# A change to a kernel

A Trainium2 kernel in raw Bass. Each change is traced through the code before it is run; then its result is given, and at the end why.

## The inputs

From the reference program:

~~~python
kernel_name = 'mk_hybrid_d2_jaxref_r8_63cb43'
~~~

The reference program's inputs, by name, type and shape:

~~~text
L0_attn_a_x: float32 [4, 256, 256]
L0_attn_a_Wq: float32 [256, 256]
L0_attn_a_bq: float32 [256]
L0_attn_a_Wk: float32 [256, 256]
L0_attn_a_bk: float32 [256]
L0_attn_a_Wv: float32 [256, 256]
L0_attn_a_bv: float32 [256]
L0_attn_a_Wo: float32 [256, 256]
L0_attn_a_bo: float32 [256]
L0_attn_b_Wq: float32 [256, 256]
L0_attn_b_bq: float32 [256]
L0_attn_b_Wk: float32 [16, 256]
L0_attn_b_bk: float32 [16]
L0_attn_b_Wv: float32 [16, 256]
L0_attn_b_bv: float32 [16]
L0_attn_b_Wo: float32 [256, 256]
L0_attn_b_bo: float32 [256]
L0_ffn_weight: float32 [256, 256]
L0_ffn_bias: float32 [256]
L0_ffn_ln_gamma: float32 [256]
L0_ffn_ln_beta: float32 [256]
L1_attn_a_Wq: float32 [256, 256]
L1_attn_a_Wkv: float32 [256, 64]
L1_attn_a_Wk: float32 [64, 256]
L1_attn_a_Wv: float32 [64, 256]
L1_attn_a_Wo: float32 [256, 256]
L1_attn_b_W_qkvz: float32 [256, 12288]
L1_attn_b_W_ba: float32 [256, 64]
L1_attn_b_conv_weight: float32 [8192, 4]
L1_attn_b_A_log: float32 [32]
L1_attn_b_dt_bias: float32 [32]
L1_attn_b_norm_weight: float32 [128]
L1_attn_b_W_out: float32 [4096, 256]
L1_ffn_gate_w: float32 [16, 256]
L1_ffn_w_gate: float32 [16, 256, 176]
L1_ffn_w_up: float32 [16, 256, 176]
L1_ffn_w_down: float32 [16, 176, 256]
L1_ffn_sw_gate: float32 [256, 352]
L1_ffn_sw_up: float32 [256, 352]
L1_ffn_sw_down: float32 [352, 256]
~~~

## The kernel

This version passes the check below. Parts that the changes do not touch are left out, as marked.

~~~python
from contextlib import ExitStack, contextmanager
import numpy as np
import concourse.bass as bass
from concourse import mybir
ALU = mybir.AluOpType
ACT = mybir.ActivationFunctionType
F32 = mybir.dt.float32
U32 = mybir.dt.uint32
I32 = mybir.dt.int32
AX = mybir.AxisListType.X
P = 128
SEQS, SEQ_LEN, DM = 4, 256, 256
TILES = SEQS * SEQ_LEN // P
HEADS, HD = 16, 16
EXPERTS, TOPK, CAP, INTER, SHARED = 16, 4, 128, 176, 352
CHUNK = 88
# ... lines 17 to 22 stand in the diff
        "ident": row == col,
        "incl": row <= col,
        "excl": row < col,
        "after": row > col,
        "ones": np.ones((P, P)),
        "block16": row // HD == col // HD,
        "head8": row // HD == np.arange(8)[None, :],
        "iota": np.broadcast_to(np.arange(EXPERTS), (P, EXPERTS)),
# ... lines 31 to 36 stand in the diff
        query = row + half * P
        seen = key[:, : (half + 1) * P]
        parts[f"strict{half}"] = np.where(seen < query, 0.0, NEG)
        window = (seen <= query) & ((query - seen < 128) | (seen < 16))
        parts[f"window{half}"] = np.where(window, 0.0, NEG)
    for level in range(FIRST_LEVEL, LEVELS):
        size = 1 << level
        pair = (row // (2 * size) == col // (2 * size)) & (row // size != col // size)
# ... lines 45 to 50 left out
    return np.concatenate([np.asarray(p, np.float32) for p in parts.values()], axis=1), at
# ... lines 52 to 67 left out
def stage(nc, *names):
    with ExitStack() as ctx:
        sems = [ctx.enter_context(nc.semaphore(n)) for n in names]
        with nc.Block() as block:
            yield (block, *sems)
        numbers = sorted(s.num for s in sems)
        start = 0
        for i, n in enumerate(numbers):
            if i + 1 == len(numbers) or numbers[i + 1] != n + 1:
                nc.sync.sem_clear(range(numbers[start], n + 1))
                start = i + 1
        nc.all_engine_barrier()
# ... lines 80 to 86 left out
class Chip:
    def __init__(self, nc, ctx, const_at, weight_at, row_at):
        def sb(name, shape):
            return ctx.enter_context(nc.sbuf_tensor(name, shape, F32))
        self.resid = sb("resid", [P, TILES, DM])
        self.normed = sb("normed", [P, TILES, DM])
        self.normed_t = sb("normed_t", [P, 2, TILES * P])
        self.ternary = sb("ternary", [P, 2, DM])
        self.consts = sb("consts", [P, max(b for _, b in const_at.values())])
        self.weights = sb("weights", [P, max(b for _, b in weight_at.values())])
        self.latent_up = sb("latent_up", [64, 2 * DM])
        self.rows = sb("rows", [1, max(b for _, b in row_at.values())])
# ... lines 99 to 109 stand in the diff
    def weight(self, name, halves=True):
        a, b = self.weight_at[name]
        w = self.weights[:, a:b]
        return w.rearrange("p (k n) -> p k n", k=2) if halves else w
    def row(self, name):
        a, b = self.row_at[name]
        return self.rows[0:1, a:b]
    def one_row(self):
        a, _ = self.const_at["ones"]
        return self.consts[0:1, a:a + P]
def spread(column, shape):
    return column.unsqueeze(column.ndim).to_broadcast(shape)
def rsqrt(dve, own, y, x, work):
    own(dve.tensor_scalar(work.bitcast(I32), x.bitcast(I32), 1, None, ALU.logical_shift_right))
    own(dve.tensor_scalar(y.bitcast(I32), work.bitcast(I32), -1.0, float(0x5F3759DF), ALU.mult, ALU.add))
    for _ in range(3):
# ... lines 126 to 157 stand in the diff
            return ctx.enter_context(nc.sbuf_tensor(f"tern_{name}_{c.part}", shape, F32))
        sums, scale, below = sb("abs_sums", [P, 1]), sb("tern_scale", [P, 1]), sb("below", [P, 2 * DM])
        w = c.weight("ffn_w", halves=False)
        flat = c.ternary[:, :, :].rearrange("p k n -> p (k n)")
        total = c.psum[:, 0, 0:1]
        with stage(nc, "own_dve", "sums_ready", "total_ready") as (block, own_dve, sums_ready, total_ready):
            @block.vector
            def _(dve):
                own = OwnResults(dve, own_dve)
                dve.wait_ge(c.background, c.background_total)
                dve.reduce_sum(sums[:, :], w, AX, apply_absolute_value=True).then_inc(sums_ready, 1)
                dve.wait_ge(total_ready, 1)
                own(dve.tensor_scalar(scale[:, :], total, 1.0 / (DM * DM), 1e-5, ALU.mult, ALU.add))
                own(dve.reciprocal(scale[:, :], scale[:, :]))
                own(dve.tensor_scalar(below[:, :], w, scale[:, 0:1], -0.5, ALU.mult, ALU.is_lt))
                own(dve.tensor_scalar(flat, w, scale[:, 0:1], 0.5, ALU.mult, ALU.is_gt))
                own(dve.tensor_tensor(flat, flat, below[:, :], ALU.subtract))
            @block.tensor
            def _(pe):
                pe.wait_ge(sums_ready, 1)
                pe.matmul(total, c.const("ones"), sums[:, :], start=True, stop=True).then_inc(total_ready, 1)
def normalise(nc, c, affine=False):
    with ExitStack() as ctx:
        def sb(name, shape):
            return ctx.enter_context(nc.sbuf_tensor(f"norm_{name}_{c.part}", shape, F32))
        stats, mean_var, rstd = sb("stats", [P, TILES, 6]), sb("mean_var", [P, TILES, 2]), sb("rstd", [P, TILES])
        var, work = sb("var_eps", [P, TILES]), sb("rsqrt_work", [P, TILES])
        with stage(nc, "own_dve", "tile_normed", "pair_turned", "all_copied") as (
                block, own_dve, tile_normed, pair_turned, all_copied):
# ... lines 187 to 207 left out
            def _(pe):
                for t in range(TILES):
                    pe.wait_ge(tile_normed, t + 1)
                    for k in range(2):
                        ins = pe.transpose(c.psum[:, 2 * (t // 4) + k, (t % 4) * P:(t % 4 + 1) * P],
                                           c.normed[:, t, k * P:(k + 1) * P], c.const("ident"))
                    ins.then_inc(pair_turned, 1)
            @block.scalar
            def _(act):
                for half in range(2):
                    act.wait_ge(pair_turned, 4 * half + 4)
                    for k in range(2):
                        dst = c.normed_t[:, k, half * 512:(half + 1) * 512]
                        src = c.psum[:, 2 * half + k, :]
                        if affine:
                            ins = act.activation(dst, src, ACT.Identity, scale=c.weight("gamma", False)[:, k:k + 1],
                                                 bias=c.weight("beta", False)[:, k:k + 1])
                        else:
                            ins = act.activation(dst, src, ACT.Copy)
                        ins.then_inc(all_copied, 1)
# ... lines 228 to 230 left out
        ins = pe.matmul(out, act_t[:, k, tile * P:(tile + 1) * P], w[:, k, :],
                        start=(k == 0), stop=(k == halves - 1 and bias is None))
    if bias is not None:
        ins = pe.matmul(out, one_row, bias, start=False, stop=True)
    return ins
def ternary_ffn(nc, c):
    with stage(nc, "tile_ready", "tile_added") as (block, tile_ready, tile_added):
        @block.tensor
        def _(pe):
            for t in range(TILES):
                token_major(pe, c.psum[:, t, 0:DM], c.normed_t, c.ternary, c.row("ffn_b"),
                            c.one_row(), t).then_inc(tile_ready, 1)
        @block.vector
        def _(dve):
            for t in range(TILES):
                dve.wait_ge(tile_ready, t + 1)
                dve.tensor_tensor(c.resid[:, t, :], c.psum[:, t, 0:DM], c.resid[:, t, :],
                                  ALU.add).then_inc(tile_added, 1)
def linear_attention(nc, c):
    with ExitStack() as ctx:
        def sb(name, shape):
            return ctx.enter_context(nc.sbuf_tensor(f"lin_{name}_{c.part}", shape, F32))
# ... lines 253 to 259 left out
        ps = c.psum
        with stage(nc, "own_dve", "q_ready", "k_ready", "v_ready", "q_copied", "k_copied", "v_copied",
# ... lines 262 to 332 left out
            def _(act):
                def copy_q(s):
# ... lines 335 to 337 left out
                    for half in range(2):
                        act.activation(q_t[:, s % 2, half, :], ps[:, 0, half * 256:(half + 1) * 256], ACT.Relu,
                                       bias=c.weight("a_bq", False)[:, half:half + 1]).then_inc(q_copied, 1)
                def copy_v(s):
# ... lines 342 to 344 left out
                    act.activation(v_one[:, s % 2, :, :, 0:128], ps[:, 2, :].rearrange("p (t h n) -> p t h n", t=2, h=2),
                                   ACT.Copy).then_inc(v_copied, 1)
                copy_q(0)
                act.wait_ge(own_dve, 1)
                copy_v(0)
                for s in range(SEQS):
# ... lines 351 to 355 left out
                    act.activation(out_t[:, :, :].rearrange("p h n -> p (h n)"), ps[:, 6, :],
                                   ACT.Copy).then_inc(turned_copied, 1)
# ... lines 358 to 360 left out
            def _(dve):
# ... lines 362 to 370 left out
                for s in range(SEQS):
# ... lines 372 to 404 left out
                    dve.tensor_tensor(c.resid[:, 2 * s:2 * s + 2, :], ps[:, 7, :].rearrange("p (t n) -> p t n", t=2),
                                      c.resid[:, 2 * s:2 * s + 2, :], ALU.add).then_inc(added, 1)
def softmax_attention(nc, c, kind):
# ... lines 408 to 410 left out
    DEPTH = 4
# ... lines 412 to 415 left out
    with ExitStack() as ctx:
        def sb(name, shape):
            return ctx.enter_context(nc.sbuf_tensor(f"soft_{name}_{c.part}", shape, F32))
# ... lines 419 to 423 left out
        top, shift, total, scale = (sb(n, [P, DEPTH, 8]) for n in ("top", "shift", "total", "scale"))
        out, out_t = sb("attn_out", [P, TILES, DM]), sb("attn_out_t", [P, 2, TILES * P])
        ps = c.psum
# ... lines 427 to 431 left out
        with stage(nc, "bank_ready", "act_copied", "dve_copied", "latent_ready", "latent_copied",
# ... lines 433 to 436 left out
            def _(pool):
                pool.wait_ge(act_copied, len(jobs))
                for g in range(2):
                    spread_keys(pool, g).then_inc(k_spread, 1)
# ... lines 441 to 474 left out
            def _(act):
                if latent:
                    for n in range(2):
                        act.wait_ge(latent_ready, n + 1)
                        act.activation(lat_t[:, n * 512:(n + 1) * 512], ps[0:64, 6 + n, :],
                                       ACT.Copy).then_inc(latent_copied, 1)
                for j, (dst, half, n) in enumerate(jobs):
                    act.wait_ge(bank_ready, j + 1)
                    to = (k_t if dst else q_t)[:, half, n * 512:(n + 1) * 512]
# ... lines 484 to 490 left out
            def _(dve):
                for t in range(0, TILES, 2):
                    dve.wait_ge(bank_ready, len(jobs) + t + 2)
                    dve.tensor_copy(v[:, t:t + 2, :], ps[:, 4 + (t // 2) % 2, :].rearrange("p (t n) -> p t n", t=2)
                                    ).then_inc(dve_copied, 1)
        with stage(nc, "own_dve", "own_act", "k_spread", "scores_ready", "masked_ready", "shift_ready",
# ... lines 497 to 500 left out
            def _(pool):
                for g in range(2, 2 * SEQS):
                    pool.wait_ge(scores_ready, 3 * (g - 1))
                    spread_keys(pool, g).then_inc(k_spread, 1)
# ... lines 505 to 545 left out
            def _(dve):
# ... lines 547 to 567 left out
                def scale_values(u):
# ... lines 569 to 573 left out
                    dve.tensor_tensor(out[:, 2 * s + tt, col:col + nh * HD].rearrange("p (h d) -> p h d", d=HD),
                                      ps[:, 6 + u % 2, 0:nh * HD].rearrange("p (h d) -> p h d", d=HD),
                                      spread(scale[:, u % DEPTH, 0:nh], [P, nh, HD]), ALU.mult).then_inc(values_scaled, 1)
# ... lines 577 to 584 left out
            def _(act):
                for u, (s, half, tt, h0, nh, nk) in enumerate(units):
                    act.wait_ge(shift_ready, u + 1)
                    if u >= 2:
                        act.wait_ge(probs_turned, u - 1)
                    if u >= DEPTH:
                        act.wait_ge(values_scaled, u - DEPTH + 1)
                    w = nk * P
                    for h in range(nh):
                        ins = act.activation(probs[:, u % 2, h * w:(h + 1) * w], masked[:, u % 2, h * w:(h + 1) * w],
                                             ACT.Exp, scale=0.25, bias=shift[:, u % DEPTH, h:h + 1],
                                             accum_out=total[:, u % DEPTH, h:h + 1])
                    ins.then_inc(probs_ready, 1)
        with stage(nc, "turned", "turned_copied", "proj_ready", "added") as (
                block, turned, turned_copied, proj_ready, added):
            @block.tensor
            def _(pe):
                for q in range(4):
                    half, n = divmod(q, 2)
                    for i in range(4):
                        t = 4 * n + i
                        ins = pe.transpose(ps[:, q, i * P:(i + 1) * P], out[:, t, half * P:(half + 1) * P],
                                           c.const("ident"))
                    ins.then_inc(turned, 1)
                pe.wait_ge(turned_copied, 4)
                for t in range(TILES):
                    token_major(pe, ps[:, 4 + t // 2, (t % 2) * DM:(t % 2 + 1) * DM], out_t, c.weight(kind + "_wo"),
                                None if latent else c.row("b_bo"), c.one_row(), t).then_inc(proj_ready, 1)
            @block.scalar
            def _(act):
                for q in range(4):
                    half, n = divmod(q, 2)
                    act.wait_ge(turned, q + 1)
                    act.activation(out_t[:, half, n * 512:(n + 1) * 512], ps[:, q, :], ACT.Copy).then_inc(turned_copied, 1)
            @block.vector
            def _(dve):
                for t in range(0, TILES, 2):
# ... lines 622 to 636 stand in the diff
            sp.dma_start(w_gu[:, e % DEEP, :, :], expert_gu[e].rearrange("(k p) n -> p k n", p=P)).then_inc(sem, 16)
            sp.dma_start(w_down[:, e % DEEP, :, :], expert_down[e].rearrange("(k p) n -> p k n", p=CHUNK)).then_inc(sem, 16)
        with ExitStack() as router:
            def rt(name, shape, dt=F32):
                return router.enter_context(nc.sbuf_tensor(f"moe_{name}_{c.part}", shape, dt))
            logits, stat = rt("logits", [P, TILES, EXPERTS]), rt("stat", [P, TILES])
            best, index = rt("best", [P, TILES, 8]), rt("index", [P, TILES, 8], U32)
# ... lines 644 to 651 stand in the diff
                        load_expert(sp, e, w_loaded)
                    sp.wait_ge(w_loaded, 32 * DEEP)
                @block.tensor
                def _(pe):
                    for t in range(TILES):
                        ins = token_major(pe, ps[:, 0, t * EXPERTS:(t + 1) * EXPERTS], c.normed_t,
                                          c.weight("gate_w"), None, None, t)
                    ins.then_inc(logits_ready, 1)
                    pe.wait_ge(picks_ready, 1)
                    flat = picks[:, :, :].rearrange("p t e -> p (t e)")
                    pe.matmul(ps[:, 1, 0:P], c.const("excl"), flat, start=True, stop=True)
                    pe.matmul(ps[:, 2, 0:P], c.const("ones"), flat, start=True, stop=True).then_inc(ranks_ready, 1)
                @block.scalar
# ... lines 665 to 670 stand in the diff
                    raw = ps[:, 0, 0:P].rearrange("p (t e) -> p t e", t=TILES)
                    full_shape = [P, TILES, EXPERTS]
                    dve.wait_ge(logits_ready, 1)
                    own(dve.reduce_max(stat[:, :], raw, AX))
                    dve.tensor_tensor(logits[:, :, :], raw, spread(stat[:, :], full_shape), ALU.subtract).then_inc(shifted, 1)
                    dve.wait_ge(exp_done, 1)
# ... lines 677 to 683 left out
                        ins = dve.max_index(index[:, t, :], best[:, t, :], logits[:, t, :])
                    own(ins)
                    own(dve.tensor_copy(index_f[:, :, :], index[:, :, :]))
                    own(dve.reduce_sum(stat[:, :], best[:, :, 0:TOPK], AX))
                    own(dve.tensor_scalar(stat[:, :], stat[:, :], 1e-20, None, ALU.add))
# ... lines 689 to 694 stand in the diff
                    own(dve.tensor_tensor(picks[:, :, :], picks[:, :, :], chosen[2][:, :, :], ALU.add))
                    dve.tensor_tensor(picks[:, :, :], picks[:, :, :], chosen[3][:, :, :], ALU.add).then_inc(picks_ready, 1)
                    own(dve.memset(before[:, 0, :], 0.0))
                    dve.wait_ge(ranks_ready, 1)
                    for t in range(1, TILES):
                        own(dve.tensor_tensor(before[:, t, :], ps[:, 2, (t - 1) * EXPERTS:t * EXPERTS],
                                              before[:, t - 1, :], ALU.add))
                    own(dve.tensor_tensor(before[:, :, :], ps[:, 1, 0:P].rearrange("p (t e) -> p t e", t=TILES),
                                          before[:, :, :], ALU.add))
                    for k in range(TOPK):
                        own(dve.tensor_tensor(held[:, :, :], chosen[k][:, :, :], before[:, :, :], ALU.mult))
                        own(dve.reduce_sum(rank[:, :], held[:, :, :], AX))
                        own(dve.tensor_scalar(full[:, :], rank[:, :], float(CAP), None, ALU.is_ge))
                        own(dve.scalar_tensor_tensor(out=spot[:, :], in0=index_f[:, :, k], scalar=float(CAP),
# ... lines 709 to 773 stand in the diff
                    e, w = j - TILES, width[j]
                    if j >= 2:
                        pe.wait_ge(mid_ready, j - 1)
                    if e >= 0:
                        pe.wait_ge(queue_copied, e + 1)
                        if e >= DEEP:
                            pe.wait_ge(w_loaded[e % DEEP], 32 * (e // DEEP))
# ... lines 781 to 795 left out
                def down(j):
# ... lines 797 to 800 left out
                    if e >= 2:
                        pe.wait_ge(out_copied, e - 1)
# ... lines 803 to 805 left out
                    ins.then_inc(down_ready, 1)
# ... lines 807 to 816 left out
            def _(act):
                for j in range(jobs + 3):
                    if TILES <= j + 1 < jobs:
                        e = j + 1 - TILES
                        act.wait_ge(queue_turned, e + 1)
                        if e >= 2:
                            act.wait_ge(gu_ready, TILES + e - 1)
                        act.activation(queue_t[:, e % 2, :, :].rearrange("p k n -> p (k n)"), ps[:, 7, 0:DM],
                                       ACT.Copy).then_inc(queue_copied, 1)
                    if j < jobs:
# ... lines 827 to 830 left out
                        act.activation(tanh[:, j % 2, 0:w], ps[:, 2 * (j % 2), 0:w], ACT.Tanh,
                                       scale=0.5).then_inc(tanh_ready, 1)
                    if 1 <= j <= jobs:
                        m = j - 1
                        act.wait_ge(mid_turned, m + 1)
                        if m >= 2:
                            act.wait_ge(down_ready, m - 1)
                        n = width[m] // CHUNK
                        act.activation(mid_t[:, m % 2, 0:n, :].rearrange("p i n -> p (i n)"), ps[0:CHUNK, 4, 0:n * P],
                                       ACT.Copy).then_inc(mid_copied, 1)
                    e = j - 3 - TILES
                    if e >= 0:
# ... lines 843 to 853 stand in the diff
                for j in range(jobs + 2):
                    if j < jobs:
                        w = width[j]
                        dve.wait_ge(tanh_ready, j + 1)
                        if j >= 2:
                            dve.wait_ge(mid_turned, j - 1)
                        own(dve.scalar_tensor_tensor(out=tanh[:, j % 2, 0:w], in0=tanh[:, j % 2, 0:w], scalar=1.0,
                                                     in1=ps[:, 2 * (j % 2), 0:w], op0=ALU.add, op1=ALU.mult))
                        dve.tensor_tensor(mid[:, j % 2, 0:w], ps[:, 2 * (j % 2) + 1, 0:w], tanh[:, j % 2, 0:w],
                                          ALU.mult).then_inc(mid_ready, 1)
                    if 2 <= j < TILES + 2:
                        t = j - 2
# ... lines 866 to 881 stand in the diff
        def sb(name, shape):
            return ctx.enter_context(nc.sbuf_tensor(f"gates_{name}_{c.part}", shape, F32))
        wide = [P, TILES, V_HEADS]
        beta, neg, u, s, s2, q, sp, g = (sb(n, wide) for n in ("g_beta", "g_neg", "g_u", "g_s", "g_s2", "g_q", "g_sp", "g_g"))
        upto, behind, rate = sb("g_upto", wide), sb("g_behind", wide), sb("g_rate", [P, V_HEADS])
        ps = c.psum
# ... lines 888 to 890 left out
        with stage(nc, "own_dve", "raw_ready", "args_ready", "exps_ready", "g_ready", "sums_ready", "sums_exp") as (
                block, own_dve, raw_ready, args_ready, exps_ready, g_ready, sums_ready, sums_exp):
            @block.tensor
            def _(pe):
                for t in range(TILES):
                    token_major(pe, ps[:, 0, t * 64:(t + 1) * 64], c.normed_t, c.weight("w_ba"), c.row("dt_bias"),
                                c.one_row(), t)
                pe.matmul(ps[:, 1, 0:V_HEADS], c.one_row(), c.row("a_log"), start=True, stop=True).then_inc(raw_ready, 1)
                pe.wait_ge(g_ready, 1)
                pe.matmul(ps[:, 2, 0:256], c.const("incl"), flat(g), start=True, stop=True)
                pe.matmul(ps[:, 3, 0:256], c.const("after"), flat(g), start=True, stop=True).then_inc(sums_ready, 1)
            @block.scalar
            def _(act):
                act.wait_ge(args_ready, 2)
                act.activation(beta[:, :, :], beta[:, :, :], ACT.Exp).then_inc(exps_ready, 1)
                act.activation(u[:, :, :], neg[:, :, :], ACT.Exp).then_inc(exps_ready, 1)
                act.activation(rate[:, :], ps[:, 1, 0:V_HEADS], ACT.Exp).then_inc(exps_ready, 1)
                act.wait_ge(sums_ready, 1)
                act.activation(flat(upto), ps[:, 2, 0:256], ACT.Exp).then_inc(sums_exp, 1)
                act.activation(flat(behind), ps[:, 3, 0:256], ACT.Exp).then_inc(sums_exp, 1)
# ... lines 911 to 940 left out
def gated_delta(nc, c, qkvz, conv, w_out, block_rows):
    BETA, G, UPTO, BEHIND = range(4)
    Q, K = 0, 1
    ident, incl, after = c.const("ident"), c.const("incl"), c.const("after")
    a, _ = c.const_at["incl"]
    causal = c.consts[:, a:a + 2 * P]
    ps = c.psum
# ... lines 948 to 966 left out
    with ExitStack() as ctx:
        def sb(name, shape):
            return ctx.enter_context(nc.sbuf_tensor(f"gd_{name}_{c.part}", shape, F32))
# ... lines 970 to 1010 left out
            def _(sp):
                load_qkv(sp, 0, first_loaded)
                load_taps(sp, 0, first_loaded)
                load_z(sp, 0, first_loaded)
                sp.wait_ge(first_loaded, 48)
            @block.vector
            def _(dve):
                dve.memset(raw[:, :, :, 0:TAPS - 1], 0.0).then_inc(cleared, 1)
                dve.memset(solved[:, :, :], 0.0).then_inc(cleared, 1)
                dve.memset(m[:, :, :, :], 0.0).then_inc(cleared, 1)
                dve.wait_ge(cleared, 3)
                diagonal = solved[:, :, :].rearrange("p c j -> p (c j)")[:, 0:BLOCK * BLOCK:BLOCK + 1]
                dve.memset(diagonal, 1.0).then_inc(cleared, 1)
        def step(head, front, back, tail):
            following = head + 1
            with stage(nc, "own_dve", "w_loaded", "wo_loaded", "gate_copied", "proj_ready", "raw_copied", "z_ready",
# ... lines 1027 to 1046 left out
                def _(sp):
                    if back:
                        for b in range(P // BLOCK):
                            rows = slice(b * BLOCK, (b + 1) * BLOCK)
                            sp.dma_start(block_rows[0, rows, :, :].rearrange("c j i -> j c i"),
                                         a_t[rows, :, :, rows].rearrange("j v t i -> j (v t) i")).then_inc(blocks_out, 16)
# ... lines 1053 to 1060 left out
                        for b in range(P // BLOCK):
                            rows = slice(b * BLOCK, (b + 1) * BLOCK)
# ... lines 1063 to 1082 left out
                    if n:
                        sp.wait_ge(w_loaded, 16 * n)
# ... lines 1085 to 1261 left out
                def _(act):
# ... lines 1263 to 1268 left out
                    def half_tanh(b):
# ... lines 1270 to 1272 left out
                        act.activation(fm[:, b, :], mixed[:, b % 2, :, :].rearrange("p s n -> p (s n)"), ACT.Tanh,
                                       scale=0.5).then_inc(conv_tanh_done, 1)
# ... lines 1275 to 1280 left out
                    def copy_m(level, g):
# ... lines 1282 to 1285 left out
                        act.activation(half_blocks(m[:, v, 4 * half:4 * half + 4, :], level, 0),
                                       half_blocks(four(g % 2), level, 0), ACT.Copy, scale=-1.0).then_inc(m_copied, 1)
# ... lines 1288 to 1297 left out
                    def copy_core(v):
# ... lines 1299 to 1301 left out
                        act.activation(core_t[:, v, :].rearrange("p (t n) -> p t n", n=P), two(2 * v), ACT.Copy,
                                       scale=c.weight("norm_w", False)[:, 0:1]).then_inc(core_copied, 1)
# ... lines 1304 to 1308 left out
                    if back:
                        for b in range(2):
                            act.activation(fm_back[:, b, :].rearrange("p (s n) -> p s n", n=P), each(fm[:, b, :].rearrange(
                                "p (t n) -> p t n", n=P), 1), ACT.Copy).then_inc(fm_handed, 1)
# ... lines 1313 to 1340 left out
                    if front:
                        act.wait_ge(k_turned, 1)
                        act.activation(k_tm[:, :, :], two(6), ACT.Copy).then_inc(k_copied, 1)
# ... lines 1344 to 1357 left out
                    if back:
                        for v in range(2):
                            act.wait_ge(state_ready, v + 1)
                            act.activation(state[:, v, :, :], four(2 + v), ACT.Copy).then_inc(state_copied, 1)
# ... lines 1362 to 1365 left out
                            act.activation(each(core[:, v, :, :], 0), four(v), ACT.Copy).then_inc(o0_copied, 1)
# ... lines 1367 to 1395 left out
                def _(dve):
                    own = OwnResults(dve, own_dve)
                    def solve_blocks():
                        dve.wait_ge(blocks_in, 16)
                        for i in range(1, BLOCK):
                            row = blocks[:, 0:i, i].unsqueeze(1).to_broadcast([P, i, i])
# ... lines 1402 to 1409 left out
                    def tap(b, n):
                        to = mixed[:, b % 2, :, :]
# ... lines 1412 to 1423 left out
                    def silu(b):
                        dve.wait_ge(conv_tanh_done, b + 1)
                        dve.scalar_tensor_tensor(out=fm[:, b, :], in0=fm[:, b, :], scalar=1.0,
                                                 in1=mixed[:, b % 2, :, :].rearrange("p s n -> p (s n)"),
                                                 op0=ALU.add, op1=ALU.mult).then_inc(fm_ready, 1)
                    def z_silu_of(q):
                        dve.wait_ge(z_tanh, q + 1)
                        zq = z_silu[:, 2 * q:2 * q + 2, :].rearrange("p t n -> p (t n)")
                        dve.scalar_tensor_tensor(out=zq, in0=zq, scalar=1.0, in1=ps[:, 4 + q, :],
                                                 op0=ALU.add, op1=ALU.mult).then_inc(z_done, 1)
                    def norm_columns():
                        dve.wait_ge(norms_ready, 4)
                        dve.tensor_scalar(flat2(norm2), ps[:, 4, 0:2 * TILES], 4e-6, None, ALU.add).then_inc(scalars_ready, 1)
# ... lines 1437 to 1453 left out
                    def mask_gram(i):
                        q = gram_order[i]
                        dve.wait_ge(gram_ready, i + 1)
                        dve.tensor_tensor(gram[:, 2 * q:2 * q + 2, :, :].rearrange("p t b n -> p t (b n)"),
                                          ps[:, 4 + q, :].rearrange("p (t n) -> p t n", t=2),
                                          causal.unsqueeze(1).to_broadcast([P, 2, 2 * P]), ALU.mult).then_inc(gram_masked, 1)
# ... lines 1460 to 1487 left out
                    if front:
                        dve.tensor_copy(gate[:, :, :, :].rearrange("p k t v -> p (k t v)"),
                                        all_gates[:, bass.ds(following * 64, 64)]).then_inc(gate_copied, 1)
# ... lines 1491 to 1498 left out
                    if tail:
                        for q in range(4):
                            dve.wait_ge(proj_out, q + 1)
                            to = c.resid[:, 2 * q:2 * q + 2, :].rearrange("p t n -> p (t n)")
                            dve.tensor_tensor(to, ps[:, q, :], to, ALU.add).then_inc(added, 1)
# ... lines 1504 to 1565 left out
                    if back:
                        for v in range(2):
                            dve.wait_ge(o1_ready, v + 1)
                            dve.tensor_tensor(each(core[:, v, :, :], 1), four(v), q_state[:, v, :, :],
                                              ALU.add).then_inc(core_ready, 1)
# ... lines 1571 to 1576 left out
def store_result(nc, c, out):
    with stage(nc, "stored") as (block, stored):
        @block.sync
        def _(sp):
            for s in range(SEQS):
                sp.dma_start(out[s].rearrange("(t p) d -> p t d", p=P),
                             c.resid[:, 2 * s:2 * s + 2, :]).then_inc(stored, 16)
            sp.wait_ge(stored, 16 * SEQS)
def build(nc, x, consts, const_at, weights, latent_up, rows, shared_down, expert_gu, expert_down,
# ... lines 1586 to 1607 stand in the diff
        for part in parts[first:upto]:
            c.part += 1
            part()
        store_result(nc, c, out)
def lay(w):
    return w.reshape(2, P, -1).transpose(1, 0, 2).reshape(P, -1)
def arrange(inputs):
    a = {k: np.asarray(v) for k, v in inputs.items()}
# ... lines 1616 to 1632 left out
    rows = {
        "a_bk": a["L0_attn_a_bk"], "a_bv": a["L0_attn_a_bv"], "a_bo": a["L0_attn_a_bo"], "ffn_b": a["L0_ffn_bias"],
        "b_bv": np.tile(a["L0_attn_b_bv"], HEADS), "b_bo": a["L0_attn_b_bo"],
# ... lines 1636 to 1639 left out
    consts, _ = constant_table()
# ... lines 1641 to 1661 left out
    _, const_at = constant_table()
# ... lines 1663 to 1672 left out
~~~

## The check

Each version is built for the chip and then run in the instruction-level simulator with its race detector on. The run must end, and the outputs must be finite and agree with the reference within bounds. A version can fail by a data race, a semaphore race, a deadlock, NaN or inf, wrong values, a read of memory that it has not written, or a refusal by the build. The simulator fills memory that was never written with NaN and refuses most reads of bytes that still belong to an earlier tile.

## Change 1, to the kernel above

~~~diff
--- before.py
+++ after.py
@@ -17,6 +17,8 @@
 K_HEADS, V_HEADS, DK, TAPS = 16, 32, 128, 4
 BLOCK, FIRST_LEVEL, LEVELS = 16, 4, 7
 NEG = -1e30
+def as_bits(whole):
+    return whole.astype(np.uint32).view(np.float32)
 def constant_table():
     row, col = np.arange(P)[:, None], np.arange(P)[None, :]
     parts = {
@@ -31,6 +33,8 @@
         "decay": np.exp(-((np.arange(2)[None, :] * P + row) / SEQ_LEN).astype(np.float32)),
         "row_valid": (np.arange(2)[None, :] * P + row) > 0,
         "row_all": np.ones((P, 2)),
+        "token": as_bits(np.arange(TILES)[None, :] * P + row),
+        "empty_slot": np.concatenate([np.zeros((P, DM)), as_bits(TILES * P + row), np.zeros((P, 1))], axis=1),
     }
     key = np.arange(SEQ_LEN)[None, :]
     for half in range(2):
@@ -99,11 +103,11 @@
         self.shared_down = sb("shared_down", [CHUNK, 4, DM])
         self.psum = ctx.enter_context(nc.psum_tensor("banks", [P, 8, 512], F32))
         self.const_at, self.weight_at, self.row_at = const_at, weight_at, row_at
-        self.zeros = sb("zeros", [P, DM])
         self.background = ctx.enter_context(nc.semaphore("background"))
+        self.filled = ctx.enter_context(nc.semaphore("filled"))
         self.part = 0
         self.software_dma = [(ctx.enter_context(nc.semaphore(f"scattered{i}")),
-                              [ctx.enter_context(nc.semaphore(f"gathered{i}_{b}")) for b in range(8)]) for i in range(2)]
+                              [ctx.enter_context(nc.semaphore(f"summed{i}_{b}")) for b in range(2)]) for i in range(2)]
     def const(self, name):
         a, b = self.const_at[name]
         return self.consts[:, a:b]
@@ -126,32 +130,35 @@
         own(dve.tensor_tensor(work, y, y, ALU.mult))
         own(dve.scalar_tensor_tensor(out=work, in0=work, scalar=-0.5, in1=x, op0=ALU.mult, op1=ALU.mult))
         own(dve.scalar_tensor_tensor(out=y, in0=work, scalar=1.5, in1=y, op0=ALU.add, op1=ALU.mult))
-def load_everything(nc, c, x, const_in, weight_in, latent_in, row_in, down_in, zero_rows):
+def load_everything(nc, c, x, const_in, weight_in, latent_in, row_in, down_in, queues, sums):
     early = c.weight_at["ffn_w"][0]
     late = c.weight_at["a_bq"][0]
-    with stage(nc, "loaded", "zero_ready") as (block, loaded, zero_ready):
+    with stage(nc, "loaded", "consts_loaded") as (block, loaded, consts_loaded):
         @block.sync
         def _(sp):
             for q in range(4):
                 sp.dma_start(c.resid[:, 2 * q:2 * q + 2, :],
                              x[q].rearrange("(t p) d -> p t d", p=P)).then_inc(loaded, 16)
-            sp.dma_start(c.consts[:, :], const_in).then_inc(loaded, 16)
+            sp.dma_start(c.consts[:, :], const_in).then_inc(consts_loaded, 16)
             sp.dma_start(c.rows[:, :], row_in).then_inc(loaded, 16)
             sp.dma_start(c.weights[:, late:], weight_in[:, late:]).then_inc(loaded, 16)
             sp.dma_start(c.weights[:, 0:early], weight_in[:, 0:early]).then_inc(loaded, 16)
             for to, src in ((c.weights[:, early:late], weight_in[:, early:late]), (c.latent_up[:, :], latent_in),
                             (c.shared_down[:, :, :], down_in)):
                 sp.dma_start(to, src).then_inc(c.background, 16)
-            sp.wait_ge(zero_ready, 1)
-            for rows in zero_rows:
+            sp.wait_ge(consts_loaded, 16)
+            empty = c.const("empty_slot")
+            for rows in queues:
                 n = rows.shape[0] // P
                 sp.dma_start(rows.rearrange("(a p) d -> p a d", p=P),
-                             c.zeros[:, :].unsqueeze(1).to_broadcast([P, n, DM])).then_inc(c.background, 16)
-            sp.wait_ge(loaded, 8 * 16)
-        @block.vector
-        def _(dve):
-            dve.memset(c.zeros[:, :], 0.0).then_inc(zero_ready, 1)
-    c.background_total = 16 * (3 + len(zero_rows))
+                             empty.unsqueeze(1).to_broadcast([P, n, DM + 2])).then_inc(c.filled, 16)
+            for rows in sums:
+                n = rows.shape[0] // P
+                sp.dma_start(rows.rearrange("(a p) d -> p a d", p=P),
+                             empty[:, 0:DM].unsqueeze(1).to_broadcast([P, n, DM])).then_inc(c.filled, 16)
+            sp.wait_ge(loaded, 7 * 16)
+    c.background_total = 16 * 3
+    c.filled_total = 16 * (len(queues) + len(sums))
 def ternary_weights(nc, c):
     with ExitStack() as ctx:
         def sb(name, shape):
@@ -622,15 +629,16 @@
                     dve.wait_ge(proj_ready, t + 2)
                     dve.tensor_tensor(c.resid[:, t:t + 2, :], ps[:, 4 + t // 2, :].rearrange("p (t n) -> p t n", t=2),
                                       c.resid[:, t:t + 2, :], ALU.add).then_inc(added, 1)
-def mixture_of_experts(nc, c, expert_gu, expert_down, queue_rows, expert_rows):
-    zero_row = EXPERTS * CAP
+def mixture_of_experts(nc, c, expert_gu, expert_down, queue_rows, token_sums):
     DEEP, RING = 8, 4
+    ID, SHARE = DM, DM + 1
     with ExitStack() as ctx:
         def sb(name, shape, dt=F32):
             return ctx.enter_context(nc.sbuf_tensor(f"moe_{name}_{c.part}", shape, dt))
         weight = sb("choice_weight", [P, TILES, 8])
         chosen = [sb(f"chosen{k}", [P, TILES, EXPERTS]) for k in range(TOPK)]
-        to_row, from_row = sb("to_row", [P, TOPK, TILES], U32), sb("from_row", [P, TOPK, TILES], U32)
+        to_row = sb("to_row", [P, TOPK, TILES], U32)
+        sent = sb("sent", [P, TOPK, TILES, DM + 2])
         ps = c.psum
         w_gu, w_down = sb("w_gu", [P, DEEP, 2, 2 * INTER]), sb("w_down", [CHUNK, DEEP, 2, DM])
         def load_expert(sp, e, sem):
@@ -644,8 +652,8 @@
             index_f = rt("index_f", [P, TILES, 8])
             picks, before = rt("picks", [P, TILES, EXPERTS]), rt("before", [P, TILES, EXPERTS])
             rank, held, full, spot = rt("rank", [P, TILES]), rt("held", [P, TILES, EXPERTS]), rt("full", [P, TILES]), rt("spot", [P, TILES])
-            with stage(nc, "own_dve", "logits_ready", "shifted", "exp_done", "picks_ready", "ranks_ready", "w_loaded") as (
-                    block, own_dve, logits_ready, shifted, exp_done, picks_ready, ranks_ready, w_loaded):
+            with stage(nc, "own_dve", "logits_ready", "shifted", "exp_done", "picks_ready", "ranks_ready", "w_loaded", "rows_copied") as (
+                    block, own_dve, logits_ready, shifted, exp_done, picks_ready, ranks_ready, w_loaded, rows_copied):
                 @block.sync
                 def _(sp):
                     for e in range(DEEP):
@@ -665,6 +673,8 @@
                 def _(act):
                     act.wait_ge(shifted, 1)
                     act.activation(logits[:, :, :], logits[:, :, :], ACT.Exp).then_inc(exp_done, 1)
+                    for k in range(TOPK):
+                        act.activation(sent[:, k, :, 0:DM], c.normed[:, :, :], ACT.Copy).then_inc(rows_copied, 1)
                 @block.vector
                 def _(dve):
                     own = OwnResults(dve, own_dve)
@@ -689,6 +699,9 @@
                     own(dve.reciprocal(stat[:, :], stat[:, :]))
                     own(dve.tensor_tensor(weight[:, :, :], best[:, :, :], spread(stat[:, :], [P, TILES, 8]), ALU.mult))
                     for k in range(TOPK):
+                        own(dve.tensor_scalar(sent[:, k, :, SHARE], weight[:, :, k], 0.5, None, ALU.mult))
+                        own(dve.tensor_copy(sent[:, k, :, ID].bitcast(U32), c.const("token").bitcast(U32)))
+                    for k in range(TOPK):
                         own(dve.tensor_tensor(chosen[k][:, :, :], c.const("iota").unsqueeze(1).to_broadcast(full_shape),
                                               spread(index_f[:, :, k], full_shape), ALU.is_equal))
                     own(dve.tensor_tensor(picks[:, :, :], chosen[0][:, :, :], chosen[1][:, :, :], ALU.add))
@@ -709,65 +722,60 @@
                                                      in1=rank[:, :], op0=ALU.mult, op1=ALU.add))
                         own(dve.scalar_tensor_tensor(out=to_row[:, k, :], in0=full[:, :], scalar=65536.0,
                                                      in1=spot[:, :], op0=ALU.mult, op1=ALU.add))
-                        own(dve.tensor_scalar(rank[:, :], spot[:, :], -1.0, float(zero_row), ALU.mult, ALU.add))
-                        own(dve.tensor_tensor(rank[:, :], rank[:, :], full[:, :], ALU.mult))
-                        own(dve.tensor_tensor(from_row[:, k, :], rank[:, :], spot[:, :], ALU.add))
         jobs = TILES + EXPERTS
-        queue, queue_t = sb("queue", [P, RING, DM]), sb("queue_t", [P, 2, 2, P])
+        queue, queue_t = sb("queue", [P, EXPERTS, DM + 2]), sb("queue_t", [P, 2, 2, P])
         tanh, mid, mid_t = sb("tanh", [P, 2, SHARED]), sb("mid", [P, 2, SHARED]), sb("mid_t", [CHUNK, 2, 4, P])
         expert_out = sb("expert_out", [P, RING, DM])
-        gathered = sb("gathered", [P, 8, DM])
+        summed = sb("summed", [P, SEQS, 2, 2, DM])
         width = [SHARED if j < TILES else INTER for j in range(jobs)]
-        scattered, gathers = c.software_dma.pop()
+        scattered, sums_done = c.software_dma.pop()
         with stage(nc, "own_dve", "queue_turned", "queue_copied", "gu_ready", "tanh_ready", "mid_ready",
                    "mid_turned", "mid_copied", "down_ready", "down_read", "out_copied", "combined",
-                   *[f"queue_loaded{b}" for b in range(RING)], *[f"out_stored{b}" for b in range(RING)],
+                   *[f"queue_loaded{e}" for e in range(EXPERTS)], *[f"sums_back{s}" for s in range(SEQS)],
                    *[f"w_loaded{b}" for b in range(DEEP)]) as (
                 block, own_dve, queue_turned, queue_copied, gu_ready, tanh_ready, mid_ready,
                 mid_turned, mid_copied, down_ready, down_read, out_copied, combined, *per_buffer):
-            queue_loaded, out_stored, w_loaded = per_buffer[:RING], per_buffer[RING:2 * RING], per_buffer[2 * RING:]
+            queue_loaded, sums_back, w_loaded = (per_buffer[:EXPERTS], per_buffer[EXPERTS:EXPERTS + SEQS],
+                                              per_buffer[EXPERTS + SEQS:])
             @block.gpsimd
             def _(pool):
+                pool.wait_ge(c.filled, c.filled_total)
                 for t in range(TILES):
                     for k in range(TOPK):
                         pool.indirect_dma_start(
                             out=queue_rows, out_offset=bass.IndirectOffsetOnAxis(ap=to_row[:, k, t:t + 1], axis=0),
-                            in_=c.normed[:, t, :], in_offset=None, bounds_check=EXPERTS * CAP - 1,
+                            in_=sent[:, k, t, :], in_offset=None, bounds_check=EXPERTS * CAP - 1,
                             oob_is_err=False).then_inc(scattered, 16)
-                for b in range(RING):
-                    pool.wait_ge(out_stored[b], 16 * EXPERTS // RING)
-                for g in range(TILES * TOPK):
-                    t, k = divmod(g, TOPK)
-                    if g >= 8:
-                        pool.wait_ge(combined, g - 7)
+                for e in range(EXPERTS):
+                    pool.wait_ge(out_copied, e + 1)
+                    if e >= 2:
+                        pool.wait_ge(sums_done[e % 2], 16 * (e // 2))
                     pool.indirect_dma_start(
-                        out=gathered[:, g % 8, :], out_offset=None, in_=expert_rows,
-                        in_offset=bass.IndirectOffsetOnAxis(ap=from_row[:, k, t:t + 1], axis=0)
-                    ).then_inc(gathers[g % 8], 16)
+                        out=token_sums[e % 2],
+                        out_offset=bass.IndirectOffsetOnAxis(ap=queue[:, e, ID:ID + 1].bitcast(U32), axis=0),
+                        in_=expert_out[:, e % RING, :], in_offset=None, compute_op=ALU.add).then_inc(sums_done[e % 2], 16)
             @block.sync
             def _(sp):
-                def load_queue(e):
-                    if e >= RING:
-                        sp.wait_ge(queue_turned, e - RING + 1)
-                    sp.dma_start(queue[:, e % RING, :], queue_rows[e * CAP:(e + 1) * CAP, :]
-                                 ).then_inc(queue_loaded[e % RING], 16)
                 sp.wait_ge(scattered, 16 * TILES * TOPK)
-                for e in range(RING):
-                    load_queue(e)
                 for e in range(EXPERTS):
-                    if e + RING < EXPERTS:
-                        load_queue(e + RING)
-                    if 2 <= e < EXPERTS - DEEP + 2:
-                        sp.wait_ge(down_ready, TILES + e - 1)
-                        load_expert(sp, e - 2 + DEEP, w_loaded[(e - 2) % DEEP])
+                    sp.dma_start(queue[:, e, :], queue_rows[e * CAP:(e + 1) * CAP, :]).then_inc(queue_loaded[e], 16)
+                for e in range(2, EXPERTS - DEEP + 2):
+                    sp.wait_ge(down_ready, TILES + e - 1)
+                    load_expert(sp, e - 2 + DEEP, w_loaded[(e - 2) % DEEP])
+                for b in range(2):
+                    sp.wait_ge(sums_done[b], 16 * EXPERTS // 2)
+                for s in range(SEQS):
+                    for b in range(2):
+                        sp.dma_start(summed[:, s, b, :, :], token_sums[b][s * SEQ_LEN:(s + 1) * SEQ_LEN, :].rearrange(
+                            "(t p) d -> p t d", p=P)).then_inc(sums_back[s], 16)
             @block.tensor
             def _(pe):
                 def turn_queue(e):
-                    pe.wait_ge(queue_loaded[e % RING], 16 * (e // RING + 1))
+                    pe.wait_ge(queue_loaded[e], 16)
                     if e:
                         pe.wait_ge(queue_copied, e)
                     for kk in range(2):
-                        ins = pe.transpose(ps[:, 7, kk * P:(kk + 1) * P], queue[:, e % RING, kk * P:(kk + 1) * P],
+                        ins = pe.transpose(ps[:, 7, kk * P:(kk + 1) * P], queue[:, e, kk * P:(kk + 1) * P],
                                            c.const("ident"))
                     ins.then_inc(queue_turned, 1)
                 def gate_and_up(j):
@@ -843,11 +851,9 @@
                         b = e % RING
                         act.wait_ge(down_ready, TILES + e + 1)
                         if e >= RING:
-                            act.wait_ge(out_stored[b], 16 * (e // RING))
+                            act.wait_ge(sums_done[e % 2], 16 * ((e - RING) // 2 + 1))
                         act.activation(expert_out[:, b, :], ps[:, 5 + (TILES + e) % 2, 0:DM], ACT.Copy,
-                                       scale=0.5).then_inc(out_copied, 1)
-                        act.wait_ge(out_copied, e + 1)
-                        act.dma_start(expert_rows[e * CAP:(e + 1) * CAP, :], expert_out[:, b, :]).then_inc(out_stored[b], 16)
+                                       scale=queue[:, e, SHARE:SHARE + 1]).then_inc(out_copied, 1)
             @block.vector
             def _(dve):
                 own = OwnResults(dve, own_dve)
@@ -866,16 +872,13 @@
                         dve.wait_ge(down_ready, t + 1)
                         dve.scalar_tensor_tensor(out=c.resid[:, t, :], in0=ps[:, 5 + t % 2, 0:DM], scalar=0.5,
                                                  in1=c.resid[:, t, :], op0=ALU.mult, op1=ALU.add).then_inc(down_read, 1)
-                for g in range(TILES * TOPK):
-                    t, k = divmod(g, TOPK)
-                    dve.wait_ge(gathers[g % 8], 16 * (g // 8 + 1))
-                    if g:
-                        dve.wait_ge(combined, g)
-                    else:
+                for seq in range(SEQS):
+                    dve.wait_ge(sums_back[seq], 32)
+                    if not seq:
                         dve.wait_ge(down_read, TILES)
-                    dve.scalar_tensor_tensor(out=c.resid[:, t, :], in0=gathered[:, g % 8, :],
-                                             scalar=weight[:, t, k:k + 1], in1=c.resid[:, t, :],
-                                             op0=ALU.mult, op1=ALU.add).then_inc(combined, 1)
+                    to = c.resid[:, 2 * seq:2 * seq + 2, :]
+                    own(dve.tensor_tensor(to, summed[:, seq, 0, :, :], to, ALU.add))
+                    dve.tensor_tensor(to, summed[:, seq, 1, :, :], to, ALU.add).then_inc(combined, 1)
 def gates_of_all_heads(nc, c, gates):
     BETA, G, UPTO, BEHIND = range(4)
     with ExitStack() as ctx:
@@ -1586,22 +1589,22 @@
           qkvz, conv, w_out, out, upto=99, first=0):
     weight_at, _ = offsets(WEIGHT_WIDTHS)
     row_at, _ = offsets(ROW_WIDTHS)
-    queues = [nc.dram_tensor(f"queue_rows{i}", [EXPERTS * CAP, DM], F32).ap() for i in range(2)]
-    outs = [nc.dram_tensor(f"expert_rows{i}", [(EXPERTS + 1) * CAP, DM], F32).ap() for i in range(2)]
+    queues = [nc.dram_tensor(f"queue_rows{i}", [EXPERTS * CAP, DM + 2], F32).ap() for i in range(2)]
+    sums = [[nc.dram_tensor(f"token_sums{i}_{b}", [(TILES + 1) * P, DM], F32).ap() for b in range(2)] for i in range(2)]
     block_rows = nc.dram_tensor("block_rows", [3, P, BLOCK, BLOCK], F32).ap()
     with ExitStack() as ctx:
         c = Chip(nc, ctx, const_at, weight_at, row_at)
         load_everything(nc, c, x, consts, weights, latent_up, rows, shared_down,
-                        queues + [o[EXPERTS * CAP:, :] for o in outs])
+                        queues, sums[0] + sums[1])
         parts = [
             lambda: (normalise(nc, c), linear_attention(nc, c), ternary_weights(nc, c)),
             lambda: (normalise(nc, c, True), ternary_ffn(nc, c)),
             lambda: (normalise(nc, c), softmax_attention(nc, c, "b")),
             lambda: (normalise(nc, c, True), ternary_ffn(nc, c)),
             lambda: (normalise(nc, c), softmax_attention(nc, c, "c")),
-            lambda: (normalise(nc, c), mixture_of_experts(nc, c, expert_gu, expert_down, queues[0], outs[0])),
+            lambda: (normalise(nc, c), mixture_of_experts(nc, c, expert_gu, expert_down, queues[0], sums[0])),
             lambda: (normalise(nc, c), gated_delta(nc, c, qkvz, conv, w_out, block_rows)),
-            lambda: (normalise(nc, c), mixture_of_experts(nc, c, expert_gu, expert_down, queues[1], outs[1])),
+            lambda: (normalise(nc, c), mixture_of_experts(nc, c, expert_gu, expert_down, queues[1], sums[1])),
         ]
         if first:
             ternary_weights(nc, c)
~~~

### Trace

1. The hunks, in order.
 - `as_bits` is added. Constants `token` [P,8] and `empty_slot` [P,258] join the table.
 - `Chip` loses `zeros`, gains semaphore `filled`, and has `summed{i}_{b}` (2 per MoE) in place of `gathered` (8).
 - `load_everything`: consts go on `consts_loaded`, the `loaded` total becomes 7*16, fills go on `c.filled`, and `background_total` is 48.
 - MoE buffers: `from_row` is dropped and `sent` [P,4,8,258] added.
 - Router: ACT writes `sent[..., 0:DM]` and DVE writes SHARE and ID; the `from_row` arithmetic is removed.
 - Main stage: `queue` has 16 slots, `summed` replaces `gathered`, pool issues scatter-adds, SP loads queues and sums, PE turns `queue[:, e]`, ACT scales by SHARE, and DVE adds two sums per sequence.
 - `build`: queue rows are 258 wide, and there are four `token_sums` of 1152 rows.

2. Constant bits. `as_bits(TILES*P + row)` is [P,1] float32 holding bits 1024..1151, which are subnormals. Concatenation with `np.zeros((P, DM))` promotes to float64, and `np.asarray(p, np.float32)` brings it back. Every float32 subnormal is exact in float64, so the bits return intact. Width is 256+1+1 = 258 = DM+2. `token` is [P,8] with value t*128+p. Consts reach SBUF and DRAM by DMA without a cast, so no arithmetic touches them.

3. Start-up counts. `loaded` receives 4 resid + rows + 2 weight pieces = 7, matching `7 * 16`. `consts_loaded` gets one DMA, and SP waits for 16 before reading `empty`. `background` gets 3 DMAs = 48, and `ternary_weights` waits for exactly that. `filled` gets 2 queues + 4 sums = 6 DMAs = 96 = `filled_total`. These fills may outlive the stage, but `filled` is a Chip semaphore and `stage` clears only its own names. Their source is `consts`, which no printed line overwrites. Pool waits for the full 96 before its first scatter, so neither the scatter nor the later add overtakes a fill.

4. Fill contents. `rearrange("(a p) d -> p a d")` puts `empty[p]` in row a*128+p: queue slot p of each expert has id 1024+p, zero data and zero share. Sums have (8+1)*128 = 1152 rows, so index 1151 is in bounds. The sums fill uses only `empty[:, 0:DM]`, all zeros.

5. Router, ACT against DVE on `sent`. ACT writes columns 0..255 while DVE writes 256 and 257: disjoint bytes. `rows_copied` has no waiter; does the next stage read early? The block closes and `nc.all_engine_barrier()` follows the clears; the existing `all_copied` tail of `normalise` is built likewise. `weight` is completed through `own(...)` before `sent[..., SHARE]` reads it. The ID copy is U32 to U32, and values to 1023 are below 2^24, so even an fp32 path is exact; the Trainium skill (VectorE page) gives that limit. Both sides are SBUF, shape [P,8].

6. Removed `from_row` lines. `rank` is rewritten by `reduce_sum` for each k, and no printed reader of `from_row` remains. The last `to_row` write is inside `own`.

7. Scatter. Source `sent[:, k, t, :]` is 258 contiguous floats, the width of the `queue_rows` rows. Dropped picks get an offset of at least 65536 and fail `bounds_check=2047`, so those slots never appear. 32 scatters give 512, which SP awaits before any of the 16 queue loads.

8. Queue loads. Each goes to its own slot and its own semaphore, so the old `queue_turned` reuse wait is no longer needed. PE waits `queue_loaded[e] >= 16`. ACT reads `queue[:, e, SHARE]` without waiting on it: is that ordered? ACT waits `down_ready >= TILES+e+1`, raised by PE matmuls after `turn_queue(e)` waited on the load. Pool reads ID after `out_copied >= e+1`, which follows ACT. The chain is complete for both.

9. Scatter-add indices. Is any destination repeated within one DMA? An expert receives a token at most once since top-4 picks are distinct, and empty slots use distinct ids 1024+p. The DMA page of the Trainium skill requires unique indices; this holds. It also permits accumulation only from GpSimd, which is the issuer.

10. Scatter-adds against each other. e=0 goes to sums 0, e=1 to sums 1; e=2 waits `sums_done[0] >= 16`, e=3 waits `sums_done[1] >= 16`; e=15 waits `sums_done[1] >= 112`, seven finished adds. The skill warns that an accumulate loses writes landing in between, but each tensor has one add in flight, and adjacent experts use different tensors. No count can mix two DMAs.

11. `expert_out` reuse. At e=4 ACT overwrites slot 0 after `sums_done[0] >= 16*(0//2+1) = 16`, the add of e=0. At e=5: `sums_done[1] >= 16`. At e=15: slot 3, last read by e=11, awaits 16*(11//2+1) = 96; e=11 is the sixth odd add, 6*16 = 96. Exact.

12. Deadlock? ACT at e=4 needs add 0, which needs `out_copied >= 1` from ACT at e=0: earlier. Pool e=2 needs add 0, already issued. SP weight loads for e=2..9 wait `down_ready` 9..16 and fill experts 8..15; none depends on SP's later waits. No cycle in the printed lines.

13. Tail. SP waits 128 on each `sums_done` (8 adds). Each `sums_back[s]` receives two DMAs, and DVE waits 32. `summed[:, s, b]` is [P,2,256], matching 256 rows as (t p). DVE first waits `down_read >= 8`, then `own` completes the first add before the second reads `to`. Each sequence uses its own `resid` pair.

14. Arithmetic. Formerly 0.5 at evacuation, then times weight; now the per-partition scale is 0.5*weight of the slot's token. It is equal up to rounding. ACT.Copy with an SBUF [P,1] scale is a form that `copy_core` also has. Empty slots give finite psum times 0.

15. Semaphores and names. The stage unpacks 13 + 28 names: 16+4+8 = 28, slices agree. 41 semaphores plus the Chip's own is below the 256 on the core, of which some are reserved.

16. Space. The MoE growth is 33024 + 12416 + 16384 − 8192 − 128 = 53504 bytes. Printed MoE buffers in the main stage sum to 256+2048+128+33024+22528+16384+16512+2048+2816+2816+4096+4096+16384 = 123136 bytes. Printed persistent ones of known size are 24576+2048+2048+4096 = 32768; that leaves about 57000 bytes of the about 212,800 for `consts`, `weights` and `rows`. Their widths are left out; the visible uses suggest somewhere near 47000 in all. This total cannot be formed exactly and remains the unsettled item. Elsewhere growth is 1064−1024 = 40 bytes.

17. Weighing. No fault is established. The riskiest new access is the read-modify-write into `token_sums`, closed by `pool.wait_ge(sums_done[e % 2], 16 * (e // 2))` and by the unique empty ids. Residual risk is SBUF space. The forecast is a pass.

Verdict before the run: it passes the check (chance of passing: 84 in 100).

### Result

The version passed the check. It also gave the right result on a Trainium2 chip.

## Why change 1 passed

A near version failed with a semaphore race:

~~~text
SemaphoreRace: PE (I-4865) waits for semaphore $218 queue_loaded0 >= 16, which can be met by SP (I-4716) (incremented it to 16) and also by SP (I-4720) (incremented it to 32): on hardware the wait may pass after either.
~~~

From that version to this one:

~~~diff
--- before.py
+++ after.py
@@ -732,9 +732,10 @@
         with stage(nc, "own_dve", "queue_turned", "queue_copied", "gu_ready", "tanh_ready", "mid_ready",
                    "mid_turned", "mid_copied", "down_ready", "down_read", "out_copied", "combined",
-                   *[f"queue_loaded{b}" for b in range(RING)], *[f"sums_back{s}" for s in range(SEQS)],
+                   *[f"queue_loaded{e}" for e in range(EXPERTS)], *[f"sums_back{s}" for s in range(SEQS)],
                    *[f"w_loaded{b}" for b in range(DEEP)]) as (
                 block, own_dve, queue_turned, queue_copied, gu_ready, tanh_ready, mid_ready,
                 mid_turned, mid_copied, down_ready, down_read, out_copied, combined, *per_buffer):
-            queue_loaded, sums_back, w_loaded = per_buffer[:RING], per_buffer[RING:RING + SEQS], per_buffer[RING + SEQS:]
+            queue_loaded, sums_back, w_loaded = (per_buffer[:EXPERTS], per_buffer[EXPERTS:EXPERTS + SEQS],
+                                              per_buffer[EXPERTS + SEQS:])
             @block.gpsimd
             def _(pool):
@@ -758,5 +759,5 @@
                 sp.wait_ge(scattered, 16 * TILES * TOPK)
                 for e in range(EXPERTS):
-                    sp.dma_start(queue[:, e, :], queue_rows[e * CAP:(e + 1) * CAP, :]).then_inc(queue_loaded[e % RING], 16)
+                    sp.dma_start(queue[:, e, :], queue_rows[e * CAP:(e + 1) * CAP, :]).then_inc(queue_loaded[e], 16)
                 for e in range(2, EXPERTS - DEEP + 2):
                     sp.wait_ge(down_ready, TILES + e - 1)
@@ -771,5 +772,5 @@
             def _(pe):
                 def turn_queue(e):
-                    pe.wait_ge(queue_loaded[e % RING], 16 * (e // RING + 1))
+                    pe.wait_ge(queue_loaded[e], 16)
                     if e:
                         pe.wait_ge(queue_copied, e)
~~~

The change gives the queue 16 slots and drops the old `sp.wait_ge(queue_turned, e - RING + 1)`, so SP issues all 16 loads back to back. That is safe because each load has its own semaphore: `.then_inc(queue_loaded[e], 16)`, met by `pe.wait_ge(queue_loaded[e], 16)`.

The near version kept four semaphores through `queue_loaded[e % RING]`. Experts 0, 4, 8 and 12 then shared `queue_loaded0`, with nothing between their issues. The message shows it: PE waits for `queue_loaded0 >= 16`, which I-4716 (to 16) or I-4720 (to 32) can meet. These are likely the loads of experts 0 and 4; the message does not name the experts.

The deciding rule is in the message and on the skill's DMA page: a DMA posts its 16 increments from engines that finish independently, so two DMAs in flight on one semaphore can fill 16 before the first has fully landed. PE could then transpose stale bytes of `queue[:, 0, :]`; on a chip that is not run.

Before the change, the same shared names were protected by the `queue_turned` wait: load e was issued only after PE had consumed load e - RING. The reused counters `sums_done` keep such a wait: `pool.wait_ge(sums_done[e % 2], 16 * (e // 2))`.

The trace in hindsight. The forecast was right. Step 8 decided it: "its own slot and its own semaphore", with the removed `queue_turned` wait named; it justified dropping that wait by the slots and the semaphores together, but did not say that the wait had also ordered the shared counters. Steps 10 and 11 recount correctly (112 and 96).

Step 15 is false: "13 + 28 names" and "41 semaphores". The stage lists 12 plain names, so 12 + 28 = 40.

Step 16 left space unsettled; its "near 47000" was a guess about widths left out, and the build settles that the kernel fits. Step 8's `down_ready` chain and step 12 rest partly on lines left out of `down`, and step 13 on `OwnResults`, which is not printed. The pass supports them for this version.

To carry over. When a change gives each DMA load its own buffer slot and drops the reuse wait, check that the wait was not also separating DMAs that share a completion semaphore; if it was, give each load in flight its own, or make each wait count every increment that is not ordered after that wait or after the increments it counts.
